# A change to a kernel

A Trainium2 kernel in raw Bass. Each change is traced through the code before it is run; then its result is given, and at the end why.

## The inputs

From the reference program:

~~~python
kernel_name = 'mk_adaln_attn_ffn_d1_seqx_r8_04c0f9'
~~~

The reference program's inputs, by name, type and shape:

~~~text
x: float32 [8, 128, 128]
itok_B_0_63: int32 [8]
condB_zX: float32 [8]
condB_zY: float32 [8]
condB_zR: float32 [8]
L0_cond_W: float32 [64, 128, 128]
L0_cond_b: float32 [64, 128]
L0_attn_Wq: float32 [128, 128]
L0_attn_bq: float32 [128]
L0_attn_Wk: float32 [128, 128]
L0_attn_bk: float32 [128]
L0_attn_Wv: float32 [128, 128]
L0_attn_bv: float32 [128]
L0_attn_Wo: float32 [128, 128]
L0_attn_bo: float32 [128]
L0_attn_Wq_lsr: float32 [16, 8, 32]
L0_attn_Wk_lsr: float32 [16, 8, 32]
L0_ffn_Wg: float32 [128, 8]
L0_ffn_W1: float32 [8, 128, 256]
L0_ffn_W2: float32 [8, 128, 256]
L0_ffn_W3: float32 [8, 256, 128]
~~~

## The kernel

This version passes the check below. Parts that the changes do not touch are left out, as marked.

~~~python
import concourse.bass as bass
from concourse import mybir
from contextlib import ExitStack
def adaln_attention_reaction_moe(
    nc: bass.Bass,
    x: bass.AP,
    category: bass.AP,
    coef_x: bass.AP,
    coef_y: bass.AP,
    coef_r: bass.AP,
    cond_w: bass.AP,
    cond_b: bass.AP,
# ... lines 13 to 27 left out
):
# ... lines 29 to 36 left out
    B, T, D = x.shape
    CATS = cond_w.shape[0]
    H, DH, RANK = wq_lsr.shape
    E, _, HID = w1.shape
    PAIRS = B // 2
    HALF = B // 2
    QR = 4
    QC = H // QR
    SLOTS = 2 * E
    GROUPS = 2 * QR
    PARTS = 3
    STACK = PARTS * PARTS * DH
    SCALE = float(RANK) ** -0.5
    MASKED = -1e30
    assert D == T == H * DH == 128 and HID == 256 and B == 8 and QC == 4
    ctx = ExitStack()
    with ctx:
        def sb(name, shape, dt=F32):
            return ctx.enter_context(nc.sbuf_tensor(name, shape, dt))
        def pb(name):
# ... lines 57 to 64 stand in the diff
                return None
            return (f + 1, n) if n < GROUPS else (f + 2, n - GROUPS)
        def tail_bank(s):
            return ps_s[(s // 2 + s % 2 + 1) % 2][:, 0:2 * T]
# ... lines 69 to 73 left out
        proj_w = sb("proj_w", [128, 3, D])
        wk_nat = sb("wk_nat", [128, D])
        lsr_nat = sb("lsr_nat", [128, 2, RANK])
        cols_in = sb("cols_in", [128, 3])
# ... lines 78 to 80 left out
        coef_rows = sb("coef_rows", [T, 3, B])
# ... lines 82 to 84 left out
        ident = sb("ident", [128, 128])
        ident_b = sb("ident_b", [128, 128], BF16)
        causal_b = sb("causal_b", [T, QC, T], BF16)
        head_rows = sb("head_rows", [128, H])
        stencil = sb("stencil", [T, T])
# ... lines 90 to 93 left out
        proj_wT = sb("proj_wT", [D, 3, 128])
# ... lines 95 to 103 left out
        coef = sb("coef", [T, PAIRS, 4, 2])
        xT = sb("xT", [D, HALF, T])
        hT = sb("hT", [D, B, T])
        qk_all = sb("qk_all", [128, PAIRS, 2, 2 * T])
# ... lines 108 to 117 stand in the diff
        probs = sb("probs", [T, 2, QC, T])
        row_sum = sb("row_sum", [T, 2, QC, QR])
        inv_sum = sb("inv_sum", [T, 2 * H])
        probsT = sb("probsT", [T, 2, QC, T])
# ... lines 122 to 142 left out
        gates = sb("gates", [T, 2, E])
        tanh_u = sb("tanh_u", [128, 2, 2 * T])
        silu_u = sb("silu_u", [128, 2, 2 * T])
# ... lines 146 to 153 stand in the diff
        ps_y = [pb("ps_y0"), pb("ps_y1")]
        ps_m = pb("ps_m")
        in_x = [sem("in_x0"), sem("in_x1")]
# ... lines 157 to 159 left out
        in_proj = sem("in_proj")
        in_wo = sem("in_wo")
        in_wk = sem("in_wk")
        in_lsr = sem("in_lsr")
        in_cols = sem("in_cols")
        in_rows = sem("in_rows")
        in_coef = sem("in_coef")
# ... lines 167 to 169 left out
        c_id = sem("c_id")
        c_causal = sem("c_causal")
        c_heads = sem("c_heads")
        c_stencil = sem("c_stencil")
        c_iota = sem("c_iota")
# ... lines 175 to 180 stand in the diff
        fold_cp = sem("fold_cp")
        wk_mm = sem("wk_mm")
        wk_cp = sem("wk_cp")
# ... lines 184 to 187 left out
        coef_done = sem("coef_done")
# ... lines 189 to 195 left out
        q_mm = sem("q_mm")
        q_cp = sem("q_cp")
        k_mm = sem("k_mm")
        k_cp = sem("k_cp")
        v_mm = sem("v_mm")
        v_cp = sem("v_cp")
        part_cp = [sem(f"part_cp{a}") for a in range(PARTS)]
        rest_done = sem("rest_done")
        q_out = [sem(f"q_out{p}") for p in range(PAIRS)]
        k_out = [sem(f"k_out{p}") for p in range(PAIRS)]
        q_in = [sem(f"q_in{p}") for p in range(PAIRS)]
        k_in = [sem(f"k_in{p}") for p in range(PAIRS)]
        stack_in = [sem("stack_in0"), sem("stack_in1")]
        v_staged = sem("v_staged")
        s_done = sem("s_done")
# ... lines 211 to 227 left out
        k_masked = sem("k_masked")
# ... lines 229 to 255 left out
        def _(sp):
            def gather_weights(half):
                for b in range(HALF * half, HALF * half + HALF):
                    cat = sp.value_load(cat_row[0:1, b:b + 1], min_val=0, max_val=CATS - 1)
                    sp.dma_start(cond_w_sb[:, b, :], cond_w[bass.ds(cat, 1), :, :].rearrange("a d h -> (a d) h"))\
                      .then_inc(in_cond_w[b], 16)
# ... lines 262 to 284 stand in the diff
                sp.dma_start(out[bass.ds(2 * f, 2)].rearrange("b t d -> t b d"), result[:, :, :])\
                  .then_inc(out_done, 16)
            sp.dma_start(cat_row[:, :], category.rearrange("(a b) -> a b", a=1)).then_inc(in_cat, 16)
            sp.dma_start(x_nat[:, 0:HALF, :], x[0:HALF].rearrange("b t d -> t b d")).then_inc(in_x[0], 16)
            sp.wait_ge(in_cat, 16)
            gather_weights(0)
            sp.dma_start(x_nat[:, HALF:B, :], x[HALF:B].rearrange("b t d -> t b d")).then_inc(in_x[1], 16)
# ... lines 292 to 303 stand in the diff
                    stage_stack(f, b)
                store(f)
            store(PAIRS - 2)
            store(PAIRS - 1)
# ... lines 308 to 356 stand in the diff
                    v_pad[:, QC * b:QC * b + QC, :].rearrange("j c (r x) -> j c r x", x=32 + DH)[:, :, :, 0:DH],
                    v_all[:, bass.ds(p, 1), b, :].rearrange("j p (c r d) -> j (p c) r d", c=QC, r=QR))\
                    .then_inc(v_staged, 1)
            def diffusion_terms(p):
                pool.wait_ge(x1_edges, p + 1)
                pool.tensor_tensor(side_sum[:, :, :], x1[:, :, 0:D], x1[:, :, 2:D + 2], ALU.add)\
                    .then_inc(side_done, 1)
                for b in range(2):
                    last = pool.tensor_scalar(react[:, b, :], x1[:, b, 1:D + 1], coef_p[:, 2, b:b + 1],
                                              coef_p[:, 3, b:b + 1], ALU.mult, ALU.add)
                last.then_inc(react_done, 1)
                pool.wait_ge(react_done, p + 1)
                pool.tensor_tensor(react_x[:, :, :], react[:, :, :], x1[:, :, 1:D + 1], ALU.mult)\
                    .then_inc(rx_done, 1)
            def place_gates(f):
# ... lines 372 to 375 left out
                pool.tensor_tensor(pick[:, :, :, :].rearrange("t b k e -> t (b k) e"), same[:, :, :],
                                   gate2[:, :, :].rearrange("t b (k a) -> t (b k) a", a=1).to_broadcast([T, 4, E]),
                                   ALU.mult).then_inc(picked, 1)
# ... lines 379 to 392 stand in the diff
                                   w12_hi[:, 1, 2 * q:2 * q + 2, :].bitcast(F32), ALU.subtract).then_inc(lo_done, 1)
            for b in range(2):
                stage_values(1, b)
# ... lines 396 to 403 left out
            with pool.Fori(0, PAIRS - 2) as f:
                body(f, True)
            body(PAIRS - 2, False)
        @block.scalar
        def _(act):
# ... lines 409 to 416 stand in the diff
                if g >= 2 or later(p):
                    act.wait_ge(pT_done, G - 1)
                if g % QR == 0 and later(p):
                    act.wait_ge(inv_done, 2 * p - 1 + g // QR)
                for c in range(QC):
                    last = nc.scalar.activation(probs[:, g % 2, c, :], ps_s[g % 2][:, T * c:T * c + T], ACT.Exp,
                                                bias=neg_max[:, g % 2, c:c + 1],
                                                accum_out=row_sum[:, g // QR, c, g % QR:g % QR + 1])
                last.then_inc(exp_done, 1)
            def copy_probsT(p, g):
                G = GROUPS * p + g
                act.wait_ge(pT_done, G + 1)
                if g >= 2 or later(p):
                    act.wait_ge(av_done, G - 1)
                nc.scalar.activation(probsT[:, g % 2, :, :], ps_t[:, :].rearrange("j (c i) -> j c i", c=QC), ACT.Copy)\
                    .then_inc(pT_cp, 1)
            def copy_yT(p):
                act.wait_ge(yT_mm, p + 1)
                nc.scalar.activation(yT[:, :, :], tail_bank(10).rearrange("h (b i) -> h b i", b=2), ACT.Identity,
                                     bias=cols_in[:, 2:3]).then_inc(yT_cp, 1)
            def copy_duT(p):
                act.wait_ge(duT_mm, p + 1)
                nc.scalar.activation(duT[:, :, :], tail_bank(14).rearrange("d (b s) -> d b s", b=2), ACT.Copy)\
# ... lines 440 to 447 left out
            def copy_xT(half):
                act.wait_ge(xT_mm, half + 1)
                if half:
                    act.wait_ge(hT_mm, half)
                nc.scalar.activation(xT[:, :, :],
                                     ps_uv[0][:, :].rearrange("d (b t) -> d b t", b=HALF), ACT.Copy).then_inc(xT_cp, 1)
            def copy_q(half):
                act.wait_ge(q_mm, half + 1)
                nc.scalar.activation(qk_all[:, 2 * half:2 * half + 2, 0, :],
                                     ps_y[0][:, :].rearrange("h (p t) -> h p t", p=2), ACT.Identity,
                                     bias=cols_in[:, 1:2]).then_inc(q_cp, 1)
            def copy_v(half):
                act.wait_ge(v_mm, half + 1)
                nc.scalar.activation(v_all[:, 2 * half:2 * half + 2, :, :],
                                     ps_uv[0][:, :].rearrange("t (p b h) -> t p b h", p=2, b=2), ACT.Copy)\
                    .then_inc(v_cp, 1)
            def first_part(p):
# ... lines 465 to 470 stand in the diff
                    act.wait_ge(in_w12[1], 16)
                nc.scalar.activation(w12_hi[:, :, 2 * q:2 * q + 2, :], w12_nat[:, :, 2 * q:2 * q + 2, :], ACT.Copy)\
                    .then_inc(hi_done, 1)
            act.wait_ge(lsr_tr, 1)
            nc.scalar.activation(lsrT[:, :, :], ps_s[1][0:RANK, 0:256].rearrange("r (i h) -> r i h", i=2), ACT.Copy)\
                .then_inc(lsr_cp, 1)
# ... lines 477 to 493 stand in the diff
            copy_yT(0)
            exps(1, 2)
            copy_probsT(1, 1)
            exps(1, 3)
            copy_probsT(1, 2)
            copy_duT(0)
            copy_probsT(1, 3)
            def body(f, ahead):
                for s in range(SLOTS):
# ... lines 503 to 511 left out
                    if group_at(f, s - 2, ahead):
                        copy_probsT(*group_at(f, s - 2, ahead))
            with act.Fori(0, PAIRS - 2) as f:
                body(f, True)
            body(PAIRS - 2, False)
            for s in range(SLOTS):
                tanh_slot(PAIRS - 1, s)
                if s == 0:
                    tanh_gap(PAIRS - 1)
        @block.vector
        def _(dve):
            def row_max(p, g):
                dve.wait_ge(s_done, GROUPS * p + g + 1)
                nc.vector.tensor_reduce(neg_max[:, g % 2, :], ps_s[g % 2][:, :].rearrange("i (c j) -> i c j", c=QC),
                                        AX, ALU.max, negate=True).then_inc(max_done, 1)
            def copy_probsT(p, g):
                G = GROUPS * p + g
                dve.wait_ge(pT_done, G + 1)
                if g >= 2 or later(p):
                    dve.wait_ge(av_done, G - 1)
# ... lines 532 to 551 stand in the diff
                    .then_inc(yraw_cp, 1)
            def invert_sums(p, b):
                dve.wait_ge(exp_done, GROUPS * p + QR * (b + 1))
                nc.vector.reciprocal(inv_sum[:, H * b:H * b + H], row_sum[:, b, :, :].rearrange("i c r -> i (c r)"))\
                    .then_inc(inv_done, 1)
            def norm_y(p):
                dve.wait_ge(ytr_done, p + 1)
                dve.wait_ge(inv_done, 2 * p + 2)
                nc.vector.tensor_tensor(
                    y_nat[:, :, :].rearrange("i b (h d) -> i (b h) d", h=H),
                    tail_bank(9).rearrange("i (n d) -> i n d", d=DH),
                    inv_sum[:, :].rearrange("i (n a) -> i n a", a=1).to_broadcast([T, 2 * H, DH]),
                    ALU.mult).then_inc(ynorm_done, 1)
            def first_residual(p):
                dve.wait_ge(o_done, p + 1)
                nc.vector.tensor_tensor(x1[:, :, 1:D + 1], tail_bank(11).rearrange("t (b d) -> t b d", b=2),
                                        xbo_all[:, bass.ds(p, 1), :, :].rearrange("t p b d -> t (p b) d"),
                                        ALU.add).then_inc(x1_done, 1)
                if later(p):
                    dve.wait_ge(react_done, p)
                nc.vector.tensor_copy(coef_p[:, :, :], coef[:, bass.ds(p, 1), :, :]
# ... lines 573 to 575 left out
            def diffuse(p):
                dve.wait_ge(side_done, p + 1)
                dve.wait_ge(rx_done, p + 1)
                for b in range(2):
                    nc.vector.scalar_tensor_tensor(du_part[:, b, :], side_sum[:, b, :], coef_p[:, 0, b:b + 1],
                                                   react_x[:, b, :], ALU.mult, ALU.add).then_inc(dup_done, 1)
# ... lines 582 to 597 left out
            def rank_experts(f):
# ... lines 599 to 604 left out
                nc.vector.tensor_tensor(gap[:, :].rearrange("t (b a) -> t b a", a=1), top8[:, :, 0:1],
                                        top8[:, :, 1:2], ALU.subtract).then_inc(gap_done, 1)
# ... lines 607 to 611 left out
            def weigh_experts(f):
                dve.wait_ge(index_f, f + 1)
                nc.vector.tensor_tensor(same[:, :, :], expert_f[:, :, :],
                                        top_f[:, :, :].rearrange("t b (k a) -> t (b k) a", a=1)
                                        .to_broadcast([T, 4, E]), ALU.is_equal).then_inc(compared, 1)
                dve.wait_ge(gap_tanh, f + 1)
                for k, sign in enumerate((0.25, -0.25)):
                    nc.vector.tensor_scalar(gate2[:, :, k:k + 1], gap_t[:, :].rearrange("t (b a) -> t b a", a=1),
                                            sign, 0.25, ALU.mult, ALU.add).then_inc(gate2_done, 1)
            def silu(f, s):
                dve.wait_ge(tanh_done, SLOTS * f + s + 1)
                nc.vector.scalar_tensor_tensor(silu_u[:, s % 2, :], tanh_u[:, s % 2, :], 1.0,
                                               ps_uv[s % 2][:, 0:2 * T], ALU.add, ALU.mult).then_inc(silu_done, 1)
            def gate_hidden(f, s):
                dve.wait_ge(silu_done, SLOTS * f + s + 1)
                nc.vector.tensor_tensor(hidden[:, s % 2, :, :].rearrange("h b t -> h (b t)"), silu_u[:, s % 2, :],
                                        ps_uv[s % 2][:, 2 * T:4 * T], ALU.mult).then_inc(hid_done, 1)
            def add_expert(f, e):
# ... lines 630 to 636 left out
                for b in range(2):
                    base = x1[:, b, 1:D + 1] if e == 0 else acc[:, b, :]
# ... lines 639 to 642 left out
            def bias_h(half):
                dve.wait_ge(hT_mm, half + 1)
                part = slice(HALF * half, HALF * half + HALF)
                nc.vector.tensor_tensor(hT[:, part, :], ps_uv[1][:, :].rearrange("d (b t) -> d b t", b=HALF),
                                        cond_bias[:, part].rearrange("d (b a) -> d b a", a=1)
                                        .to_broadcast([D, HALF, T]), ALU.add).then_inc(hT_cp, 1)
            def bias_k(half):
                dve.wait_ge(k_mm, half + 1)
                nc.vector.tensor_scalar(qk_all[:, 2 * half:2 * half + 2, 1, :],
                                        ps_y[1][:, :].rearrange("h (p t) -> h p t", p=2), bk_fold[:, 0:1], None,
                                        ALU.add).then_inc(k_cp, 1)
            def w1_rest(q):
                dve.wait_ge(hi_done, q + 1)
                nc.vector.tensor_tensor(w12_lo[:, 0, 2 * q:2 * q + 2, :], w12_nat[:, 0, 2 * q:2 * q + 2, :],
                                        w12_hi[:, 0, 2 * q:2 * q + 2, :].bitcast(F32), ALU.subtract)\
                    .then_inc(lo_done, 1)
            nc.vector.memset(v_pad[:, :, :], 0.0).then_inc(c_zero, 1)
            nc.vector.memset(result[:, :, :], 0.0).then_inc(out_done, 1)
            dve.wait_ge(c_id, 2)
            nc.vector.tensor_copy(ident_b[:, :], ident[:, :]).then_inc(c_id, 1)
# ... lines 663 to 666 left out
            nc.vector.tensor_copy(expert_f[:, :, :], expert_i[:, :, :]).then_inc(cast_done, 1)
            dve.wait_ge(cast_done, 3)
# ... lines 669 to 675 stand in the diff
            nc.vector.scalar_tensor_tensor(
                fold[:, :].rearrange("k (h d) -> k h d", h=H), ps_t[:, 0:128].rearrange("k (h d) -> k h d", h=H), SCALE,
                head_rows[:, :].rearrange("k (h a) -> k h a", a=1).to_broadcast([128, H, DH]), ALU.mult, ALU.mult)\
# ... lines 679 to 682 left out
            bias_h(0)
            dve.wait_ge(wk_mm, 1)
            nc.vector.tensor_copy(wkT[:, :], ps_y[1][:, 0:128]).then_inc(wk_cp, 1)
# ... lines 686 to 719 stand in the diff
            dve.wait_ge(xbo_done, 2)
            dve.wait_ge(coef_done, 4)
            first_residual(0)
            row_max(1, 3)
            diffuse(0)
            invert_sums(1, 0)
            row_max(1, 4)
            split_duT(0)
            def body(f, ahead):
                for s in range(SLOTS):
                    if s >= 3 and s % 2 == 1:
                        add_expert(f, (s - 3) // 2)
                    if s >= 2 and s % 2 == 0 and group_at(f, s - 1, ahead):
                        row_max(*group_at(f, s - 1, ahead))
# ... lines 734 to 769 left out
        def _(pe):
            mm = nc.tensor.matmul
            def transpose_x(half):
                pe.wait_ge(in_x[half], 16)
                if half:
                    pe.wait_ge(v_cp, half)
                for b in range(HALF):
                    last = nc.tensor.transpose(ps_uv[0][:, T * b:T * b + T], x_nat[:, HALF * half + b, :], ident[:, :])
                last.then_inc(xT_mm, 1)
            def condition(half):
                pe.wait_ge(xT_cp, half + 1)
                if half:
                    pe.wait_ge(hT_cp, half)
                for b in range(HALF):
                    pe.wait_ge(in_cond_w[HALF * half + b], 16)
                    last = mm(ps_uv[1][:, T * b:T * b + T], cond_w_sb[:, HALF * half + b, :],
                              xT[:, b, :], start=True, stop=True)
                last.then_inc(hT_mm, 1)
            def project_q(half):
                pe.wait_ge(hT_cp, half + 1)
                if half:
                    pe.wait_ge(q_cp, half)
                mm(ps_y[0][:, :], proj_wT[:, 0, :], hT[:, HALF * half:HALF * half + HALF, :],
                   start=True, stop=True).then_inc(q_mm, 1)
            def project_k(half):
                if half:
                    pe.wait_ge(k_cp, half)
                mm(ps_y[1][:, :], wkT[:, :], hT[:, HALF * half:HALF * half + HALF, :],
                   start=True, stop=True).then_inc(k_mm, 1)
            def project_v(half):
                pe.wait_ge(xT_cp, half + 1)
                for b in range(HALF):
                    last = mm(ps_uv[0][:, D * b:D * b + D], hT[:, HALF * half + b, :], proj_wT[:, 1, :],
                              start=True, stop=True)
                last.then_inc(v_mm, 1)
            def scores(p, g):
                G = GROUPS * p + g
                b, r = g // QR, g % QR
                first_pair = isinstance(p, int) and p == 0
                if first_pair:
# ... lines 810 to 817 stand in the diff
                    pe.wait_ge(exp_done, G - 1)
                if later(p) and 2 <= g <= 5:
                    pe.wait_ge({2: yT_cp, 3: x1_done, 4: duT_cp, 5: top_done}[g], p)
                mm(ps_s[g % 2][:, :], ident_b[:, :], causal_b[:, :, :], start=True, stop=False, skip_group_check=True)
                if first_pair:
                    last = mm(ps_s[g % 2][:, :], qk_all[:, 0, 0, T * b:T * b + T], k_head[:, b, r, :, :],
                              start=False, stop=True, skip_group_check=True)
# ... lines 825 to 831 stand in the diff
                G = GROUPS * p + g
                pe.wait_ge(exp_done, G + 1)
                if g >= 1 or later(p):
                    pe.wait_ge(pT_cp, G)
                for c in range(QC):
                    last = nc.tensor.transpose(ps_t[:, T * c:T * c + T], probs[:, g % 2, c, :], ident[:, :])
                last.then_inc(pT_done, 1)
            def weigh_values(p, g):
                b, r = g // QR, g % QR
                pe.wait_ge(pT_cp, GROUPS * p + g + 1)
                if r == 0:
                    pe.wait_ge(v_staged, 2 * p + b + 1)
                if g == 0 and later(p):
                    pe.wait_ge(yraw_cp, p)
                for c in range(QC):
                    last = mm(ps_m[32 * c:32 * c + 32, T * b:T * b + T], v_pad[:, QC * b + c, 32 * r:32 * r + 32],
                              probsT[:, g % 2, c, :], start=r == 0, stop=r == QR - 1)
                last.then_inc(av_done, 1)
            def transpose_y(p):
                pe.wait_ge(yraw_cp, p + 1)
                for b in range(2):
                    last = nc.tensor.transpose(tail_bank(9)[:, D * b:D * b + D], yT_raw[:, b, :], ident[:, :])
                last.then_inc(ytr_done, 1)
            def transpose_y_back(p):
                pe.wait_ge(ynorm_done, p + 1)
                for b in range(2):
                    last = nc.tensor.transpose(tail_bank(10)[:, T * b:T * b + T], y_nat[:, b, :], ident[:, :])
# ... lines 859 to 864 left out
            def laplace_tokens(p):
                pe.wait_ge(x1_done, p + 1)
                mm(tail_bank(13), stencil[:, :], x1[:, :, 1:D + 1], start=True, stop=True).then_inc(lap_done, 1)
# ... lines 868 to 872 left out
            def score_experts(p):
                pe.wait_ge(duT_cp, p + 1)
                for b in range(2):
                    last = mm(tail_bank(15)[:, E * b:E * b + E], duT[:, b, :], w_gate_sb[:, :], start=True, stop=True)
                last.then_inc(lg_mm, 1)
            def expert_up(f, s):
# ... lines 879 to 883 left out
                for i in range(2):
# ... lines 885 to 887 left out
                    mm(into, w_hi, duT_hi[:, :], start=True, stop=False)
                    mm(into, w_hi, duT_lo[:, :], start=False, stop=False)
                    last = mm(into, w_lo, duT_hi[:, :], start=False, stop=True)
                last.then_inc(uv_done, 1)
            def expert_down(f, s):
# ... lines 893 to 896 left out
                for b in range(2):
                    last = mm(ps_y[e % 2][:, D * b:D * b + D], hidden[:, s % 2, b, :], w3_sb[:, e, c, :],
# ... lines 899 to 909 stand in the diff
            last.then_inc(lsr_tr, 1)
# ... lines 911 to 916 stand in the diff
            pe.wait_ge(fold_cp, 1)
            pe.wait_ge(in_wk, 16)
            pe.wait_ge(in_cols, 48)
            mm(ps_y[1][:, 0:128], wk_nat[:, :], fold[:, :], start=True, stop=True)
            mm(ps_y[1][:, 128:129], fold[:, :], cols_in[:, 0:1], start=True, stop=True).then_inc(wk_mm, 1)
            pe.wait_ge(proj_cp, 1)
            pe.wait_ge(cb_cp, 1)
            project_q(0)
# ... lines 925 to 945 stand in the diff
            transpose_y_back(0)
            scores(1, 2)
            transpose_probs(1, 1)
            project_out(0)
            weigh_values(1, 1)
            scores(1, 3)
            transpose_probs(1, 2)
            pe.wait_ge(c_stencil, 6)
            laplace_tokens(0)
            weigh_values(1, 2)
            transpose_du(0)
            scores(1, 4)
# ... lines 958 to 960 left out
            pe.wait_ge(lo_done, 2 * QC)
            pe.wait_ge(in_w3, 16)
            def body(f, ahead):
                for s in range(SLOTS):
                    expert_up(f, s)
                    if group_at(f, s, ahead):
                        scores(*group_at(f, s, ahead))
# ... lines 968 to 1014 left out
~~~

## The check

Each version is built for the chip and then run in the instruction-level simulator with its race detector on. The run must end, and the outputs must be finite and agree with the reference within bounds. A version can fail by a data race, a semaphore race, a deadlock, NaN or inf, wrong values, a read of memory that it has not written, or a refusal by the build. The simulator fills memory that was never written with NaN and refuses most reads of bytes that still belong to an earlier tile.

## Change 1, to the kernel above

~~~diff
--- before.py
+++ after.py
@@ -57,8 +57,8 @@
             return ctx.enter_context(nc.psum_tensor(name, [128, 512], F32))
         def sem(name):
             return ctx.enter_context(nc.semaphore(name))
-        def stack_of(p, i, rows):
-            return stack[rows, :, i, :, :] if p == 1 else stack_kept[rows, p - 2, :, i, :, :]
+        def stack_of(p, i):
+            return stack[:, i, :, :] if p == 1 else stack_kept[:, p - 2, i, :, :]
         def group_at(f, s, ahead):
             n = (s + 9) // 2
             if s % 2 == 0 or (n >= GROUPS and not ahead):
@@ -108,10 +108,10 @@
         qk_parts = sb("qk_parts", [128, PAIRS, PARTS, 2, 2 * T], BF16)
         qk_rest = sb("qk_rest", [128, 2, 2 * T])
         k_head = sb("k_head", [128, 2, QR, QC, T])
-        stack_kept = sb("stack_kept", [STACK, PAIRS - 2, 2, 2, H, T], BF16)
+        stack_kept = sb("stack_kept", [STACK, PAIRS - 2, 2, H, 2 * T], BF16)
         v_all = sb("v_all", [T, PAIRS, 2, D])
         xbo_all = sb("xbo_all", [T, PAIRS, 2, D])
-        stack = sb("stack", [STACK, 2, 2, H, T], BF16)
+        stack = sb("stack", [STACK, 2, H, 2 * T], BF16)
         v_pad = sb("v_pad", [T, 2 * QC, 160])
         coef_p = sb("coef_p", [T, 4, 2])
         neg_max = sb("neg_max", [T, 2, QC])
@@ -146,8 +146,8 @@
         hidden = sb("hidden", [128, 2, 2, T])
         acc = sb("acc", [T, 2, D])
         result = sb("result", [T, 2, D])
-        q_trip = nc.dram_tensor("q_trip", [PAIRS, PARTS, DH, 2, H, T], BF16).ap()
-        k_trip = nc.dram_tensor("k_trip", [PAIRS, 2 * PARTS - 1, DH, 2, H, T], BF16).ap()
+        q_trip = nc.dram_tensor("q_trip", [PAIRS, PARTS, DH, H, 2 * T], BF16).ap()
+        k_trip = nc.dram_tensor("k_trip", [PAIRS, 2 * PARTS - 1, DH, H, 2 * T], BF16).ap()
         ps_uv = [pb("ps_uv0"), pb("ps_uv1")]
         ps_s = [pb("ps_s0"), pb("ps_s1")]
         ps_t = pb("ps_t")
@@ -175,6 +175,8 @@
         c_zero = sem("c_zero")
         proj_tr = sem("proj_tr")
         proj_cp = sem("proj_cp")
+        wo_tr = sem("wo_tr")
+        wo_cp = sem("wo_cp")
         lsr_tr = sem("lsr_tr")
         lsr_cp = sem("lsr_cp")
         fold_mm = sem("fold_mm")
@@ -262,23 +264,23 @@
             def through_dram(p):
                 for a in range(PARTS):
                     sp.wait_ge(part_cp[a], p)
+                    sp.dma_start(q_trip[p, a].rearrange("d h t -> h d t"), qk_parts[:, p, a, 0, :])\
+                      .then_inc(q_out[p], 16)
                     for row in ([a, a + PARTS] if a < PARTS - 1 else [a]):
-                        for b in range(2):
-                            sp.dma_start(k_trip[p, row, :, b].rearrange("d h t -> h d t"),
-                                         qk_parts[:, p, a, 1, T * b:T * b + T]).then_inc(k_out[p], 16)
-                    for b in range(2):
-                        sp.dma_start(q_trip[p, a, :, b].rearrange("d h t -> h d t"),
-                                     qk_parts[:, p, a, 0, T * b:T * b + T]).then_inc(q_out[p], 16)
-                sp.wait_ge(k_out[p], 16 * 2 * (2 * PARTS - 1))
-                sp.wait_ge(q_out[p], 16 * 2 * PARTS)
-                for g in range(PARTS):
-                    rows = slice(PARTS * DH * g, PARTS * DH * (g + 1))
-                    sp.dma_start(stack_of(p, 1, rows), k_trip[p, g:g + PARTS].rearrange("a d b h t -> (a d) b h t"))\
-                      .then_inc(k_in[p], 16)
-                    sp.dma_start(stack_of(p, 0, rows), q_trip[p].rearrange("a d b h t -> (a d) b h t"))\
-                      .then_inc(q_in[p], 16)
+                        sp.dma_start(k_trip[p, row].rearrange("d h t -> h d t"), qk_parts[:, p, a, 1, :])\
+                          .then_inc(k_out[p], 16)
+                sp.wait_ge(q_out[p], 16 * PARTS)
+                sp.dma_start(stack_of(p, 0), q_trip[p].rearrange("(g a) d h t -> g (a d) h t", g=1)
+                             .to_broadcast([PARTS, PARTS * DH, H, 2 * T])).then_inc(q_in[p], 16)
+                sp.wait_ge(k_out[p], 16 * (2 * PARTS - 1))
+                row = H * 2 * T
+                first = k_trip[p]
+                sp.dma_start(stack_of(p, 1),
+                             bass.AP(first.tensor, first.offset, [[DH * row, PARTS], [row, PARTS * DH], [1, row]]))\
+                  .then_inc(k_in[p], 16)
             def stage_stack(f, b):
-                sp.dma_start(stack[:, b, :, :, :], stack_kept[:, bass.ds(f, 1), b, :, :, :]
+                sp.dma_start(stack[:, :, :, T * b:T * b + T],
+                             stack_kept[:, bass.ds(f, 1), :, :, T * b:T * b + T]
                              .rearrange("k p i h t -> k (p i) h t")).then_inc(stack_in[b], 16)
             def store(f):
                 sp.wait_ge(acc_done, E * f + E)
@@ -292,12 +294,13 @@
             gather_weights(1)
             for i, w in enumerate((w1, w2)):
                 sp.dma_start(w12_nat[:, i, :, :], w.rearrange("e d h -> d e h")).then_inc(in_w12[i], 16)
+            through_dram(1)
             sp.dma_start(w3_sb[:, :, :, :], w3.rearrange("e (c h) d -> h e c d", c=2)).then_inc(in_w3, 16)
-            for p in range(1, PAIRS):
+            for p in range(2, PAIRS):
                 through_dram(p)
             for p in range(2, PAIRS):
-                sp.wait_ge(k_in[p], 16 * PARTS)
-                sp.wait_ge(q_in[p], 16 * PARTS)
+                sp.wait_ge(k_in[p], 16)
+                sp.wait_ge(q_in[p], 16)
             with sp.Fori(0, PAIRS - 2) as f:
                 for b in range(2):
                     sp.wait_ge(s_done, GROUPS * f + GROUPS + QR * (b + 1))
@@ -308,49 +311,48 @@
             sp.wait_ge(out_done, 16 * PAIRS + 1)
         @block.gpsimd
         def _(pool):
+            pool.memset(ident[:, :], 0.0).then_inc(c_id, 1)
+            pool.wait_ge(c_id, 1)
+            pool.affine_select(out=ident[:, :], in_=ident[:, :], compare_op=ALU.not_equal, fill=1.0,
+                               base=0, pattern=[[-1, 128]], channel_multiplier=1).then_inc(c_id, 1)
             pool.dma_start(cat_i[:, :], category.rearrange("(a b) -> a b", a=1).to_broadcast([CATS, B]))\
                 .then_inc(in_cond_b, 16)
             pool.dma_start(cond_b_sb[:, :], cond_b).then_inc(in_cond_b, 16)
-            for i, v in enumerate((bk, bq, bv)):
-                pool.dma_start(cols_in[:, i:i + 1], v.rearrange("(p a) -> p a", a=1)).then_inc(in_cols, 16)
-            pool.memset(ident[:, :], 0.0).then_inc(c_id, 1)
-            pool.memset(causal_b[:, :, :], 0.0).then_inc(c_causal, 1)
-            pool.memset(head_rows[:, :], 1.0).then_inc(c_heads, 1)
-            pool.memset(stencil[:, :], 0.0).then_inc(c_stencil, 1)
             pool.iota(part_i[:, :], pattern=[[0, 1]], base=0, channel_multiplier=1).then_inc(c_iota, 1)
             pool.iota(expert_i[:, :, :], pattern=[[0, 4], [1, E]], base=0, channel_multiplier=0).then_inc(c_iota, 1)
-            pool.wait_ge(c_id, 1)
-            pool.affine_select(out=ident[:, :], in_=ident[:, :], compare_op=ALU.not_equal, fill=1.0,
-                               base=0, pattern=[[-1, 128]], channel_multiplier=1).then_inc(c_id, 1)
+            pool.memset(head_rows[:, :], 1.0).then_inc(c_heads, 1)
             pool.wait_ge(c_heads, 1)
             pool.affine_select(out=head_rows[:, :], in_=head_rows[:, :], compare_op=ALU.is_ge, fill=0.0,
                                base=0, pattern=[[-DH, H]], channel_multiplier=1).then_inc(c_heads, 1)
             pool.wait_ge(c_heads, 2)
             pool.affine_select(out=head_rows[:, :], in_=head_rows[:, :], compare_op=ALU.is_ge, fill=0.0,
                                base=DH - 1, pattern=[[DH, H]], channel_multiplier=-1).then_inc(c_heads, 1)
-            pool.dma_start(proj_w[:, 2, :], wo).then_inc(in_wo, 16)
+            pool.memset(causal_b[:, :, :], 0.0).then_inc(c_causal, 1)
+            pool.wait_ge(c_causal, 1)
+            pool.affine_select(out=causal_b[:, :, :], in_=causal_b[:, :, :], compare_op=ALU.is_ge, fill=MASKED,
+                               base=0, pattern=[[0, QC], [-1, T]], channel_multiplier=1).then_inc(c_causal, 1)
             pool.dma_start(bo_rows[:, :], bo.rearrange("(a d) -> a d", a=1).to_broadcast([T, D])).then_inc(in_rows, 16)
             for i, v in enumerate((coef_x, coef_y, coef_r)):
                 pool.dma_start(coef_rows[:, i, :], v.rearrange("(a b) -> a b", a=1).to_broadcast([T, B]))\
                     .then_inc(in_coef, 16)
             pool.dma_start(w_gate_sb[:, :], w_gate).then_inc(in_gate, 16)
-            pool.wait_ge(c_causal, 1)
-            pool.affine_select(out=causal_b[:, :, :], in_=causal_b[:, :, :], compare_op=ALU.is_ge, fill=MASKED,
-                               base=0, pattern=[[0, QC], [-1, T]], channel_multiplier=1).then_inc(c_causal, 1)
-            for n, (first, size, base, value) in enumerate(
-                    [(0, T, 0, -2.0), (0, T, 1, 1.0), (0, T, -1, 1.0), (0, 1, -1, 2.0), (T - 1, 1, 2 - T, 2.0)]):
-                pool.wait_ge(c_stencil, n + 1)
-                cells = stencil[:, first:first + size]
-                pool.affine_select(out=cells, in_=cells, compare_op=ALU.not_equal, fill=value,
-                                   base=base, pattern=[[-1, size]], channel_multiplier=1).then_inc(c_stencil, 1)
-            def mask_keys(rows):
-                for r in rows:
-                    for c in range(QC):
-                        h = QR * c + r
-                        last = pool.tensor_scalar(k_head[:, :, r, c, :],
-                                                  qk_all[:, 0, 1, :].rearrange("k (b t) -> k b t", b=2),
-                                                  head_rows[:, h:h + 1], None, ALU.mult)
-                    last.then_inc(k_masked, 1)
+            def second_difference():
+                pool.memset(stencil[:, :], 0.0).then_inc(c_stencil, 1)
+                for n, (first, size, base, value) in enumerate(
+                        [(0, T, 0, -2.0), (0, T, 1, 1.0), (0, T, -1, 1.0), (0, 1, -1, 2.0), (T - 1, 1, 2 - T, 2.0)]):
+                    pool.wait_ge(c_stencil, n + 1)
+                    cells = stencil[:, first:first + size]
+                    pool.affine_select(out=cells, in_=cells, compare_op=ALU.not_equal, fill=value,
+                                       base=base, pattern=[[-1, size]], channel_multiplier=1).then_inc(c_stencil, 1)
+            def rests(p):
+                pool.wait_ge(part_cp[0], p)
+                if p > 1:
+                    pool.wait_ge(part_cp[2], p - 1)
+                pool.tensor_tensor(qk_rest[:, :, :], qk_all[:, p, :, :], qk_parts[:, p, 0, :, :], ALU.subtract)\
+                    .then_inc(rest_done, 1)
+                pool.wait_ge(part_cp[1], p)
+                pool.tensor_tensor(qk_parts[:, p, 2, :, :], qk_rest[:, :, :], qk_parts[:, p, 1, :, :],
+                                   ALU.subtract).then_inc(part_cp[2], 1)
             def stage_values(p, b):
                 pool.wait_ge(av_done, GROUPS * p - GROUPS + QR * (b + 1))
                 pool.tensor_copy(
@@ -379,14 +381,16 @@
                 pool.wait_ge(picked, f + 1)
                 pool.tensor_tensor(gates[:, :, :], pick[:, :, 0, :], pick[:, :, 1, :], ALU.add)\
                     .then_inc(gates_done, 1)
-            pool.wait_ge(k_cp, 1)
-            mask_keys(range(QR))
+            rests(1)
+            second_difference()
             pool.wait_ge(in_rows, 16)
             for half in range(2):
                 pool.wait_ge(in_x[half], 16)
                 for b in range(HALF * half, HALF * half + HALF):
                     last = pool.tensor_tensor(xbo_all[:, b // 2, b % 2, :], x_nat[:, b, :], bo_rows[:, :], ALU.add)
                 last.then_inc(xbo_done, 1)
+            rests(2)
+            rests(3)
             for q in range(QC):
                 pool.wait_ge(hi_done, q + 1)
                 pool.tensor_tensor(w12_lo[:, 1, 2 * q:2 * q + 2, :], w12_nat[:, 1, 2 * q:2 * q + 2, :],
@@ -409,8 +413,11 @@
             for i, w in enumerate((wq_lsr, wk_lsr)):
                 act.dma_start(lsr_nat[:, i, :], w.rearrange("h d r -> (h d) r")).then_inc(in_lsr, 16)
             act.dma_start(wk_nat[:, :], wk).then_inc(in_wk, 16)
-            for i, w in enumerate((wq, wv)):
-                act.dma_start(proj_w[:, i, :], w).then_inc(in_proj, 16)
+            act.dma_start(proj_w[:, 0, :], wq).then_inc(in_proj, 16)
+            for i, v in enumerate((bk, bq, bv)):
+                act.dma_start(cols_in[:, i:i + 1], v.rearrange("(p a) -> p a", a=1)).then_inc(in_cols, 16)
+            act.dma_start(proj_w[:, 1, :], wv).then_inc(in_proj, 16)
+            act.dma_start(proj_w[:, 2, :], wo).then_inc(in_wo, 16)
             def exps(p, g):
                 G = GROUPS * p + g
                 act.wait_ge(max_done, G + 1)
@@ -465,6 +472,9 @@
                 act.wait_ge(q_cp, p // 2 + 1)
                 act.wait_ge(k_cp, p // 2 + 1)
                 nc.scalar.activation(qk_parts[:, p, 0, :, :], qk_all[:, p, :, :], ACT.Copy).then_inc(part_cp[0], 1)
+            def second_part(p):
+                act.wait_ge(rest_done, p)
+                nc.scalar.activation(qk_parts[:, p, 1, :, :], qk_rest[:, :, :], ACT.Copy).then_inc(part_cp[1], 1)
             def round_w12(q):
                 if q == 0:
                     act.wait_ge(in_w12[0], 16)
@@ -477,17 +487,17 @@
             copy_xT(0)
             act.wait_ge(in_cols, 48)
             copy_q(0)
+            first_part(1)
             copy_v(0)
-            first_part(1)
-            copy_xT(1)
-            copy_q(1)
-            copy_v(1)
+            second_part(1)
+            fill = {1: [lambda: copy_xT(1)], 3: [lambda: copy_q(1)],
+                    4: [lambda: copy_v(1), lambda: first_part(2), lambda: round_w12(0)],
+                    5: [lambda: second_part(2), lambda: first_part(3), lambda: round_w12(1)],
+                    6: [lambda: second_part(3), lambda: round_w12(2)], 7: [lambda: round_w12(3)]}
             for g in range(GROUPS):
                 exps(0, g)
-                if g < 2:
-                    first_part(g + 2)
-                if g >= GROUPS - QC:
-                    round_w12(g - GROUPS + QC)
+                for step in fill.get(g, []):
+                    step()
             exps(1, 0)
             exps(1, 1)
             copy_probsT(1, 0)
@@ -532,20 +542,18 @@
                 nc.vector.tensor_copy(probsT[:, g % 2, :, :], ps_t[:, :].rearrange("j (c i) -> j c i", c=QC))\
                     .then_inc(pT_cp, 1)
             def stage_first_values():
+                dve.wait_ge(c_zero, 1)
+                dve.wait_ge(v_cp, 1)
                 nc.vector.tensor_copy(
                     v_pad[:, :, :].rearrange("j n (r x) -> j n r x", r=QR)[:, :, :, 0:DH],
                     v_all[:, 0, :, :].rearrange("j b (c r d) -> j (b c) r d", c=QC, r=QR)).then_inc(v_staged, 2)
-            def other_parts(p):
-                dve.wait_ge(part_cp[0], p)
-                if p > 1:
-                    dve.wait_ge(part_cp[2], p - 1)
-                nc.vector.tensor_tensor(qk_rest[:, :, :], qk_all[:, p, :, :], qk_parts[:, p, 0, :, :], ALU.subtract)\
-                    .then_inc(rest_done, 1)
-                dve.wait_ge(rest_done, p)
-                nc.vector.tensor_copy(qk_parts[:, p, 1, :, :], qk_rest[:, :, :]).then_inc(part_cp[1], 1)
-                dve.wait_ge(part_cp[1], p)
-                nc.vector.tensor_tensor(qk_parts[:, p, 2, :, :], qk_rest[:, :, :], qk_parts[:, p, 1, :, :],
-                                        ALU.subtract).then_inc(part_cp[2], 1)
+            def mask_keys(r):
+                for c in range(QC):
+                    h = QR * c + r
+                    last = nc.vector.tensor_scalar(k_head[:, :, r, c, :],
+                                                   qk_all[:, 0, 1, :].rearrange("k (b t) -> k b t", b=2),
+                                                   head_rows[:, h:h + 1], None, ALU.mult)
+                last.then_inc(k_masked, 1)
             def copy_yraw(p):
                 dve.wait_ge(av_done, GROUPS * p + GROUPS)
                 nc.vector.tensor_copy(yT_raw[:, :, :], ps_m[:, 0:2 * T].rearrange("h (b i) -> h b i", b=2))\
@@ -669,7 +677,7 @@
             nc.vector.tensor_scalar(onehot[:, :], cat_f[:, :], part_f[:, 0:1], None, ALU.is_equal)\
                 .then_inc(onehot_done, 1)
             dve.wait_ge(proj_tr, 1)
-            nc.vector.tensor_copy(proj_wT[:, :, :], ps_s[0][:, 0:384].rearrange("d (i h) -> d i h", i=3))\
+            nc.vector.tensor_copy(proj_wT[:, 0:2, :], ps_s[0][:, 0:256].rearrange("d (i h) -> d i h", i=2))\
                 .then_inc(proj_cp, 1)
             dve.wait_ge(fold_mm, 1)
             dve.wait_ge(c_heads, 3)
@@ -686,34 +694,37 @@
             nc.vector.tensor_copy(bk_fold[:, :], ps_y[1][:, 128:129]).then_inc(wk_cp, 1)
             dve.wait_ge(wk_cp, 2)
             bias_k(0)
-            dve.wait_ge(c_zero, 1)
-            dve.wait_ge(v_cp, 1)
-            stage_first_values()
-            bias_h(1)
-            other_parts(1)
-            bias_k(1)
-            dve.wait_ge(in_coef, 48)
-            def rows(i):
-                return coef_rows[:, i, :].rearrange("t (p b) -> t p b", b=2)
-            nc.vector.tensor_copy(coef[:, :, 0, :], rows(0)).then_inc(coef_done, 1)
-            nc.vector.tensor_copy(coef[:, :, 1, :], rows(1)).then_inc(coef_done, 1)
-            nc.vector.tensor_scalar(coef[:, :, 2, :], rows(2), -1.0, None, ALU.mult).then_inc(coef_done, 1)
-            nc.vector.scalar_tensor_tensor(coef[:, :, 3, :], rows(0), -2.0, rows(2), ALU.mult, ALU.add)\
-                .then_inc(coef_done, 1)
-            fill = {0: lambda: other_parts(2), 1: lambda: other_parts(3), 4: lambda: w1_rest(0),
-                    5: lambda: w1_rest(1), 6: lambda: w1_rest(2), 7: lambda: w1_rest(3)}
+            dve.wait_ge(k_cp, 1)
+            mask_keys(0)
+            mask_keys(1)
+            dve.wait_ge(wo_tr, 1)
+            nc.vector.tensor_copy(proj_wT[:, 2, :], ps_m[:, 0:128]).then_inc(wo_cp, 1)
+            def prepare_coefficients():
+                def rows(i):
+                    return coef_rows[:, i, :].rearrange("t (p b) -> t p b", b=2)
+                dve.wait_ge(in_coef, 48)
+                nc.vector.tensor_copy(coef[:, :, 0, :], rows(0)).then_inc(coef_done, 1)
+                nc.vector.tensor_copy(coef[:, :, 1, :], rows(1)).then_inc(coef_done, 1)
+                nc.vector.tensor_scalar(coef[:, :, 2, :], rows(2), -1.0, None, ALU.mult).then_inc(coef_done, 1)
+                nc.vector.scalar_tensor_tensor(coef[:, :, 3, :], rows(0), -2.0, rows(2), ALU.mult, ALU.add)\
+                    .then_inc(coef_done, 1)
+            fill = {0: lambda: mask_keys(2), 1: lambda: (mask_keys(3), stage_first_values()), 3: lambda: bias_h(1),
+                    4: lambda: bias_k(1), 5: lambda: (prepare_coefficients(), w1_rest(0)),
+                    6: lambda: w1_rest(1), 7: lambda: w1_rest(2)}
             for g in range(GROUPS):
                 row_max(0, g)
-                if g >= 1:
-                    copy_probsT(0, g - 1)
+                if g >= 2:
+                    copy_probsT(0, g - 2)
                 if g == QR:
                     invert_sums(0, 0)
                 if g in fill:
                     fill[g]()
             row_max(1, 0)
+            copy_probsT(0, GROUPS - 2)
+            w1_rest(3)
+            row_max(1, 1)
             copy_probsT(0, GROUPS - 1)
             invert_sums(0, 1)
-            row_max(1, 1)
             copy_yraw(0)
             norm_y(0)
             row_max(1, 2)
@@ -810,8 +821,8 @@
                     pe.wait_ge(k_masked, r + 1)
                 elif isinstance(p, int) and p == 1:
                     if g == 0:
-                        pe.wait_ge(q_in[1], 16 * PARTS)
-                        pe.wait_ge(k_in[1], 16 * PARTS)
+                        pe.wait_ge(q_in[1], 16)
+                        pe.wait_ge(k_in[1], 16)
                 elif r == 0:
                     pe.wait_ge(stack_in[b], 16 * (p - 1))
                 if g >= 2 or later(p):
@@ -825,7 +836,8 @@
                 else:
                     for c in range(QC):
                         h = QR * c + r
-                        last = mm(ps_s[g % 2][:, T * c:T * c + T], stack[:, b, 0, h, :], stack[:, b, 1, h, :],
+                        last = mm(ps_s[g % 2][:, T * c:T * c + T], stack[:, 0, h, T * b:T * b + T],
+                                  stack[:, 1, h, T * b:T * b + T],
                                   start=False, stop=True, skip_group_check=True)
                 last.then_inc(s_done, 1)
             def transpose_probs(p, g):
@@ -899,11 +911,6 @@
                               start=c == 0 and b == 0, stop=c == 1, skip_group_check=True)
                 last.then_inc(y_done, 1)
             pe.wait_ge(c_id, 2)
-            pe.wait_ge(in_proj, 32)
-            pe.wait_ge(in_wo, 16)
-            for i in range(3):
-                last = nc.tensor.transpose(ps_s[0][:, 128 * i:128 * i + 128], proj_w[:, i, :], ident[:, :])
-            last.then_inc(proj_tr, 1)
             pe.wait_ge(in_lsr, 32)
             for i in range(2):
                 last = nc.tensor.transpose(ps_s[1][0:RANK, 128 * i:128 * i + 128], lsr_nat[:, i, :], ident[:, :])
@@ -911,6 +918,10 @@
             transpose_x(0)
             pe.wait_ge(lsr_cp, 1)
             mm(ps_t[:, 0:128], lsrT[:, 1, :], lsrT[:, 0, :], start=True, stop=True).then_inc(fold_mm, 1)
+            pe.wait_ge(in_proj, 32)
+            for i in range(2):
+                last = nc.tensor.transpose(ps_s[0][:, 128 * i:128 * i + 128], proj_w[:, i, :], ident[:, :])
+            last.then_inc(proj_tr, 1)
             pe.wait_ge(onehot_done, 1)
             mm(ps_y[0][:, 0:B], cond_b_sb[:, :], onehot[:, :], start=True, stop=True).then_inc(cb_mm, 1)
             condition(0)
@@ -925,21 +936,31 @@
             pe.wait_ge(wk_cp, 2)
             project_k(0)
             project_v(0)
+            pe.wait_ge(in_wo, 16)
+            nc.tensor.transpose(ps_m[:, 0:128], proj_w[:, 2, :], ident[:, :]).then_inc(wo_tr, 1)
             pe.wait_ge(c_id, 3)
             pe.wait_ge(c_causal, 2)
-            transpose_x(1)
-            condition(1)
-            project_q(1)
-            project_k(1)
-            project_v(1)
-            for g in range(GROUPS + 2):
-                if g <= GROUPS:
-                    scores(g // GROUPS, g % GROUPS)
-                if 1 <= g <= GROUPS:
-                    transpose_probs(0, g - 1)
+            for g in range(GROUPS + 1):
+                scores(g // GROUPS, g % GROUPS)
+                if g == 1:
+                    transpose_x(1)
+                if g == 2:
+                    condition(1)
+                if g == 3:
+                    project_q(1)
+                    project_k(1)
+                if g == 4:
+                    project_v(1)
                 if g >= 2:
-                    weigh_values(0, g - 2)
+                    transpose_probs(0, g - 2)
+                if g == 3:
+                    pe.wait_ge(wo_cp, 1)
+                if g >= 3:
+                    weigh_values(0, g - 3)
             scores(1, 1)
+            transpose_probs(0, GROUPS - 1)
+            weigh_values(0, GROUPS - 2)
+            weigh_values(0, GROUPS - 1)
             transpose_probs(1, 0)
             transpose_y(0)
             weigh_values(1, 0)
~~~

### Trace

1. The hunks in order.
- `stack_of`, `stack`, `stack_kept`, `q_trip`, `k_trip`: batch moves from an outer dim into the last dim, `2 * T`.
- New semaphores `wo_tr`, `wo_cp`.
- `through_dram`: fewer, wider DMAs; `stage_stack`: still one DMA, new slices. `q_out`, `k_out`, `q_in`, `k_in` counts change.
- SP order: `through_dram(1)` goes before the w3 load.
- Pool: constants reordered, `mask_keys` removed, `rests(p)` added (`qk_rest`, `qk_parts`, `rest_done`, `part_cp`).
- Scalar: loads of `cols_in` and `wo` added, `second_part` added, second-half copies put into the `exps(0, g)` loop.
- Vector: `mask_keys` added, `other_parts` removed, `proj_wT` split, `bias_h(1)` and `bias_k(1)` put into the row-max loop, `copy_probsT` lags by two.
- PE: new wait counts, new stack slices, `wo` transposed into `ps_m`, second-half projections put between the scores of pair 0.

2. Layout. H = 16, DH = 8, STACK = 72, row = 16*256 = 4096. Is the hand-built source right? It has dims [3, 24, 4096] with steps 8*4096, 4096, 1. Group g, row k reads k_trip row 8g + k, so parts g to g+2; the last is 8*2 + 23 = 39 of 40 rows. The destination is 72 partitions by 4096 elements, in the same order. The q source is broadcast over three groups: 3*24*4096 elements, also equal. A repeated DMA source is allowed by the Trainium skill's DMA page. Head h and batch b sit at `[:, i, h, T*b:T*b+T]`, which is what PE reads.

3. DMA counts. Per pair, q_out gets 3 increments of 16 (wait 48) and k_out gets 2+2+1 = 5 (wait 80). Each `_in` gets 16, and both waiters ask for 16. `stage_stack(f, b)` writes only the columns of batch b, after `s_done` reaches 8f + 8 + 4(b+1); for f=0, b=0 that is 12, the end of pair 1's first batch. The counts agree.

4. Three-part split. For p=1: Scalar `first_part(1)` makes part_cp[0] = 1; Pool subtracts, rest_done = 1; Scalar `second_part(1)` makes part_cp[1] = 1; Pool then writes part 2. For p=2 Pool waits `part_cp[2] >= 1` before rewriting `qk_rest`, and Scalar's read of it already ended under part_cp[1]. All operands are in SBUF, so Pool may hold them. Scalar is past `second_part(1)` without needing any pair 0 score. This chain orders itself.

5. `ps_m` and wo. PE transposes into `ps_m[:, 0:128]`, Vector copies it out and increments wo_cp, and PE waits `wo_cp >= 1` at g=3, before the first `weigh_values(0, 0)`. Vector reaches that copy after `mask_keys(1)`, needing only wo_tr. No overlap remains on that bank.

6. Removed waits before the first scores. Formerly `project_q(1)` ran before `scores(0, 0)` and carried `pe.wait_ge(q_cp, half)`, i.e. q_cp >= 1. Now `scores(0, 0)` reads `qk_all[:, 0, 0, ...]` with only `pe.wait_ge(k_masked, r + 1)`. Does k_masked imply q_cp? Vector's printed chain to `mask_keys(0)`, from proj_tr on, is proj_tr, fold_mm, c_heads, hT_mm, wk_mm, wk_cp, k_mm, k_cp. Scalar's `copy_q(0)` comes after `copy_xT(0)`, the only Scalar copy of this half that PE waits on before `scores(0, 0)` (xT_cp). The wo, ident_b and causal waits involve no q copy. So on the printed lines the read at g=0 and g=1 is not ordered after `copy_q(0)`. At g=2 exp_done >= 1 covers it, since Scalar's exp follows its copy. In time, the q copy would very likely land long before, as the k bias and four masked multiplies stand between; the missing edge is real but needs the detector to judge by order, not by overlap.

7. Do the interleaved loops progress? PE trips against Vector trips:
- g=0: PE `scores(0,0)` needs k_masked 1, done before the loop. Vector `row_max(0,0)`, `mask_keys(2)`.
- g=1: PE `scores(0,1)`, then `transpose_x(1)` needs v_cp 1, given by Scalar's `copy_v(0)`. Vector `row_max(0,1)`, `mask_keys(3)`, first values.
- g=2: PE `scores(0,2)` needs exp_done 1; `condition(1)` needs xT_cp 2, which Scalar gives after `exps(0,1)`; hT_mm becomes 2. Then `transpose_probs(0,0)`, pT_done = 1. Vector `row_max(0,2)`, `copy_probsT(0,0)` needs pT_done 1: met, pT_cp = 1.
- g=3: PE `scores(0,3)` needs exp_done 2 and k_masked 4: met, s_done = 4. Then comes `project_q(1)`.

8. What does `project_q(1)` wait for? `pe.wait_ge(hT_cp, half + 1)` is hT_cp >= 2. hT_cp stands at 1 from `bias_h(0)`; the second increment comes from `bias_h(1)`, which is `fill[3]` on Vector.

9. Where is Vector? In its trip g=3 it runs `row_max(0, 3)`, then `if g >= 2: copy_probsT(0, g - 2)`, i.e. `copy_probsT(0, 1)`, and only after that `fill[g]()`. That copy has G = 1 and waits `dve.wait_ge(pT_done, G + 1)`, pT_done >= 2.

10. Who raises pT_done to 2? `transpose_probs(0, 1)` on PE, trip g=3, under `if g >= 2`, which stands after the `if g == 3` block holding `project_q(1)`. PE waits for Vector's `bias_h(1)`, and Vector waits for PE's transpose behind the blocked `project_q(1)`. Could an earlier trip supply it? At g=2 only `transpose_probs(0, 0)` is issued, so pT_done is 1. Could Scalar take the copy? Its `copy_probsT` calls begin with pair 1, and it would need the same pT_done anyway. Each queue is in order for these waits, so the cycle holds on every schedule.

11. Remaining places. Scalar then finishes `exps(0, 3)` (max_done 4 is available) and stops in `copy_q(1)` on q_mm 2, also behind the cycle. Pool stops at `rests(2)` on part_cp[0] >= 2, and SP in `through_dram(2)`. The w12 split and output path are never reached.

12. Weighing. Two faults stand: the unordered read of `qk_all` in `scores(0, 0)`, whose report depends on how the detector judges a copy that ended in time, and the PE/Vector cycle at g=3, certain on every schedule. The cycle ranks first: the expectation is a hang with hT_cp at 1 and pT_done at 1, with a data race on `qk_all` as the second possibility.

Verdict before the run: it deadlocks (chance of passing: 3 in 100).

### Result

The version failed with a data race.

~~~text
RaceCondition: Single-core race (core 0)
READ(qk_all) without proper synchronization with prior op WRITE(qk_all) which is Activation instruction #12, but this READ is only synchronized with Activation instructions through #11.
Prior Instruction I-437 : ACT Activation wait:S[q_mm]>=1 out=[dt.float32@qk_all_set:[[2048, 128], [512, 2], [1, 256]]] in=[dt.float32@ps_y0_set:[[512, 128], [1, 512]], dt.float32@cols_in_set+1:[[3, 128], [1, 1]], 1, 0] func=ActivationFunctionType.Identity  update:S[q_cp]++1
Current Instruction I-1562 :  PE Matmult out=[dt.float32@ps_s0_set:[[512, 128], [1, 512]]] in=[dt.float32@k_head_set:[[4096, 128], [1, 512]], dt.float32@qk_all_set:[[2048, 128], [1, 128]]] start_tensor_calc=False stop_tensor_calc=True tile_size=(128, 128) tile_position=(0, 0)  update:S[s_done]++1
~~~

## Trying a fix

Step 6 found this read: PE's I-1562 in `scores(0, 0)` against I-437, `copy_q(0)`, Activation #12, while PE's order reaches only #11. One `q_cp >= 1` wait before the loop covers every first-pair score. Steps 8 to 10's separate cycle is mended by moving `bias_h(1)` to trip 2.

~~~diff
--- before.py
+++ after.py
@@ -709,5 +709,5 @@
                 nc.vector.scalar_tensor_tensor(coef[:, :, 3, :], rows(0), -2.0, rows(2), ALU.mult, ALU.add)\
                     .then_inc(coef_done, 1)
-            fill = {0: lambda: mask_keys(2), 1: lambda: (mask_keys(3), stage_first_values()), 3: lambda: bias_h(1),
+            fill = {0: lambda: mask_keys(2), 1: lambda: (mask_keys(3), stage_first_values()), 2: lambda: bias_h(1),
                     4: lambda: bias_k(1), 5: lambda: (prepare_coefficients(), w1_rest(0)),
                     6: lambda: w1_rest(1), 7: lambda: w1_rest(2)}
@@ -941,4 +941,5 @@
             pe.wait_ge(c_id, 3)
             pe.wait_ge(c_causal, 2)
+            pe.wait_ge(q_cp, 1)
             for g in range(GROUPS + 1):
                 scores(g // GROUPS, g % GROUPS)
~~~

`copy_q(0)` needs no score, so the new wait ends. In trip 2 PE issues `condition(1)` and `transpose_probs(0, 0)` before `project_q(1)`, so Vector reaches `bias_h(1)` and raises hT_cp to 2. The copies lagging by two then find their counts through trip 8. Risks are the wider DMAs, which the early stop may have left unrun, and waits on left-out lines; a pass is the likelier end. Chance of passing: 80 in 100.

The patched version passed the check.

The run confirms that the two edits together pass the check; the patched version was not run on a chip. The `q_cp` wait cures the race. The move of `bias_h(1)` takes away the cycle by the printed waits, but no run tested either edit alone. The wait also holds back the `causal_b` matmul of `scores(0, 0)`, which reads no q. It could stand in the `first_pair` branch just before the second matmul instead.

## Why change 1 failed

A read of what another engine wrote needs a chain of waits and queue order that reaches that write. The message and the code decide this, and the Trainium skill's architecture page calls unsynced concurrent access to the same memory a real hazard. In the passing kernel `project_q(1)` stood before all scores and carried `pe.wait_ge(q_cp, half)`; the change moved it to g = 3. A chip could read stale q, although the copy would likely land first (not run).

The trace in hindsight. Step 6 found the race, but step 12 ranked it wrongly. It said the report "depends on how the detector judges a copy that ended in time", and gave first place to the cycle as "certain on every schedule". The missing edge is just as certain on every schedule, and `scores(0, 0)` is issued at g = 0, three trips before the cycle. Program order alone would have shown which is met first.

Steps 8 to 10 stand by the printed waits, but no run shows that hang. The patched version does not have the cycle, since `bias_h(1)` now stands in `fill[2]`.

Step 11 is false about Scalar. `exps(0, 3)` itself waits `pT_done` >= G - 1 = 2 while it stands at 1, so Scalar stops inside it and never reaches `copy_q(1)`.

To carry over. When a change moves a call past a consumer, list the waits that the call carried for that consumer (here `q_cp` in `project_q(1)`). When two faults remain, rank a read with no wait chain to its writer by where it is issued, not by how likely the timing is to hide it.
